# Final combine stage: result loads, residual add and output stores moved to per-unit buffers with a ring of load semaphores, plus an early Silu on ScalarE

A Trainium2 kernel in raw Bass, reviewed for correctness before it was run.

## The reference

~~~python
import numpy as np
import jax
import jax.numpy as jnp
def _softmax(x, axis=-1):
    return jax.nn.softmax(x, axis=axis)
def _gelu(x):
    return jax.nn.gelu(x, approximate=True)
def _silu(x):
    return jax.nn.silu(x)
def _sigmoid(x):
    return jax.nn.sigmoid(x)
def _layernorm(x, axis=-1, eps=1e-05):
    m = jnp.mean(x, axis=axis, keepdims=True)
    v = jnp.var(x, axis=axis, keepdims=True)
    return (x - m) / jnp.sqrt(v + eps)
def _scatter_add(tgt, idx, src, axis=0):
    return tgt.at[idx].add(src)
def _segment_sum(src, seg, n):
    return jax.ops.segment_sum(src, seg, n)
kernel_name = 'mk_metaformer_d1_conv_nhwc512_r4_fe1062'
def setup_inputs(seed: int=0):
    np.random.seed(seed)
    _w = jnp.asarray
    def _rec_inputs():
        import jax
        import jax.numpy as jnp
        _gk = jax.random.key(seed)
        x = -0.000125 + 0.9999 * jax.random.normal(jax.random.fold_in(_gk, 1), (16, 16, 16, 128), jnp.float32)
        return x
    x = _rec_inputs()
    def _L0_conv_setup():
        import jax, jax.numpy as jnp
        import numpy as np
        B, H, W, C = (16, 16, 16, 128)
        DIM, VDIM = (64, 64)
        key = jax.random.key(seed)
        ks = jax.random.split(key, 5)
        s = 0.02
        return {'x': jax.random.normal(ks[0], (B, H, W, C), jnp.float32), 'Wq': jax.random.normal(ks[1], (C, DIM), jnp.float32) * s, 'bq': jnp.zeros((DIM,), jnp.float32), 'Wk': jax.random.normal(ks[2], (C, VDIM), jnp.float32) * s, 'bk': jnp.zeros((VDIM,), jnp.float32), 'Wv': jax.random.normal(ks[3], (C, VDIM), jnp.float32) * s, 'bv': jnp.zeros((VDIM,), jnp.float32), 'Wr': jax.random.normal(ks[4], (DIM, C), jnp.float32) * s, 'br': jnp.zeros((C,), jnp.float32)}
    _L0_conv_all = _L0_conv_setup()
    _L0_conv_in = {k: v for k, v in _L0_conv_all.items() if k in ('Wq', 'bq', 'Wk', 'bk', 'Wv', 'bv', 'Wr', 'br')}
    del _L0_conv_all
    def _L0_ffn_setup():
        import jax, jax.numpy as jnp
        import numpy as np
        NUM_EXPERTS = 8
        TOP_K = 2
        key = jax.random.key(seed)
        ks = jax.random.split(key, 6)
        B, S, D, F, E = (2, 512, 128, 384, NUM_EXPERTS)
        scale = 0.02
        return {'x': jax.random.normal(ks[0], (B, S, D), dtype=jnp.float32), 'Wg': jax.random.normal(ks[1], (D, E), dtype=jnp.float32) * scale, 'W1': jax.random.normal(ks[2], (E, D, F), dtype=jnp.float32) * scale, 'W2': jax.random.normal(ks[3], (E, F, D), dtype=jnp.float32) * scale, 'W3': jax.random.normal(ks[4], (E, D, F), dtype=jnp.float32) * scale, 'b3': jax.random.normal(ks[5], (E, F), dtype=jnp.float32) * scale}
    _L0_ffn_all = _L0_ffn_setup()
    _L0_ffn_in = {k: v for k, v in _L0_ffn_all.items() if k in ('Wg', 'W1', 'W2', 'W3', 'b3')}
    del _L0_ffn_all
    return {'x': x, 'L0_conv_Wq': _L0_conv_in['Wq'], 'L0_conv_bq': _L0_conv_in['bq'], 'L0_conv_Wk': _L0_conv_in['Wk'], 'L0_conv_bk': _L0_conv_in['bk'], 'L0_conv_Wv': _L0_conv_in['Wv'], 'L0_conv_bv': _L0_conv_in['bv'], 'L0_conv_Wr': _L0_conv_in['Wr'], 'L0_conv_br': _L0_conv_in['br'], 'L0_ffn_Wg': _L0_ffn_in['Wg'], 'L0_ffn_W1': _L0_ffn_in['W1'], 'L0_ffn_W2': _L0_ffn_in['W2'], 'L0_ffn_W3': _L0_ffn_in['W3'], 'L0_ffn_b3': _L0_ffn_in['b3']}
def reference(x, L0_conv_Wq, L0_conv_bq, L0_conv_Wk, L0_conv_bk, L0_conv_Wv, L0_conv_bv, L0_conv_Wr, L0_conv_br, L0_ffn_Wg, L0_ffn_W1, L0_ffn_W2, L0_ffn_W3, L0_ffn_b3):
    import jax
    import jax.numpy as jnp
    def _L0_conv_ref(x, Wq, bq, Wk, bk, Wv, bv, Wr, br):
        import jax, jax.numpy as jnp
        import numpy as np
        B, H, W, C = (16, 16, 16, 128)
        DIM, VDIM = (64, 64)
        b, h, w, c = x.shape
        n = h * w
        q = (x @ Wq + bq).reshape(b, n, -1)
        k = (x @ Wk + bk).reshape(b, n, -1)
        v = (x @ Wv + bv).reshape(b, n, -1)
        attention_maps = jax.nn.softmax(k, axis=1)
        attention_vectors = jax.nn.softmax(v, axis=1)
        global_descriptors = jnp.einsum('bnd,bnv->bvd', q, attention_maps)
        out = jnp.einsum('bvd,bnv->bnd', global_descriptors, attention_vectors)
        out = out.reshape(b, h, w, -1)
        return out @ Wr + br
    def _L0_ffn_ref(x, Wg, W1, W2, W3, b3):
        import jax, jax.numpy as jnp
        import numpy as np
        NUM_EXPERTS = 8
        TOP_K = 2
        logits = jnp.einsum('bsd,de->bse', x, Wg)
        top_logits, top_idx = jax.lax.top_k(logits, TOP_K)
        top_w = jax.nn.softmax(top_logits, axis=-1)
        onehot = jax.nn.one_hot(top_idx, NUM_EXPERTS, dtype=x.dtype)
        C = jnp.sum(onehot * top_w[..., None], axis=-2)
        h = jnp.einsum('bsd,edf->bsef', x, W1)
        g = jnp.einsum('bsd,edf->bsef', x, W3) + b3
        act = jax.nn.silu(h) * g
        out = jnp.einsum('bse,bsef,efd->bsd', C, act, W2)
        return out
    def _gn(v, G=32, eps=1e-05):
        B_, H_, W_, C_ = v.shape
        g = v.reshape(B_, H_, W_, G, C_ // G)
        m = jnp.mean(g, axis=(1, 2, 4), keepdims=True)
        s = jnp.var(g, axis=(1, 2, 4), keepdims=True)
        return ((g - m) / jnp.sqrt(s + eps)).reshape(v.shape)
    def _ln_c(v, eps=1e-06):
        m = jnp.mean(v, axis=-1, keepdims=True)
        s = jnp.var(v, axis=-1, keepdims=True)
        return (v - m) / jnp.sqrt(s + eps)
    def _ln_t(v, eps=1e-05):
        m = jnp.mean(v, axis=-1, keepdims=True)
        s = jnp.var(v, axis=-1, keepdims=True)
        return (v - m) / jnp.sqrt(s + eps)
    def _to_tokens(v):
        B_, H_, W_, C_ = v.shape
        return v.reshape(B_, H_ * W_, C_)
    def _from_tokens(t, like):
        return t.reshape(like.shape)
    x = x + _L0_conv_ref(_ln_c(x), L0_conv_Wq, L0_conv_bq, L0_conv_Wk, L0_conv_bk, L0_conv_Wv, L0_conv_bv, L0_conv_Wr, L0_conv_br)
    t = _to_tokens(x)
    t = t + _L0_ffn_ref(_ln_t(t), L0_ffn_Wg, L0_ffn_W1, L0_ffn_W2, L0_ffn_W3, L0_ffn_b3)
    x = _from_tokens(t, x)
    return x
_drawn_inputs = setup_inputs
def setup_inputs(seed=0):
    import zlib
    import numpy as np
    out = dict(_drawn_inputs(seed))
    spreads = {'L0_conv_bq': (0.0, 0.8),
     'L0_conv_bk': (0.0, 0.8),
     'L0_conv_bv': (0.0, 0.8),
     'L0_conv_br': (0.0, 0.1)}
    factors = {'L0_conv_Wq': 8.0,
     'L0_conv_Wk': 8.0,
     'L0_conv_Wv': 8.0,
     'L0_conv_Wr': 8.0,
     'L0_ffn_Wg': 8.0,
     'L0_ffn_W1': 7.884,
     'L0_ffn_W2': 7.832,
     'L0_ffn_W3': 7.863,
     'L0_ffn_b3': 8.0}
    for name, (base, spread) in spreads.items():
        noise = np.random.default_rng([zlib.crc32(name.encode()), seed]).standard_normal(out[name].shape)
        drawn = base * np.exp(spread * noise) if base else spread * noise
        out[name] = jnp.asarray(drawn.astype(out[name].dtype))
    for name, factor in factors.items():
        out[name] = (out[name] * factor).astype(out[name].dtype)
    return out
~~~

## The kernel before

This version passed the check below.

Parts that the change does not touch are left out, as marked.

~~~python
from contextlib import ExitStack
import concourse.bass as bass
from concourse import mybir
F32 = mybir.dt.float32
F32R = mybir.dt.float32r
BF16 = mybir.dt.bfloat16
I32 = mybir.dt.int32
U32 = mybir.dt.uint32
ALU = mybir.AluOpType
ACT = mybir.ActivationFunctionType
AX = mybir.AxisListType
P = 128
LN_C_EPS = 1e-6
LN_T_EPS = 1e-5
def ds(start, size):
    return slice(start, start + size) if isinstance(start, int) else bass.ds(start, size)
class Step:
    def __init__(self, pair, offset):
        self.pair, self.offset = pair, offset
        self.par = offset % 2
        self.half = pair + offset // 2
        self.n = pair * 2 + offset
    def shift(self, k):
        return Step(self.pair, self.offset + k)
class Slot:
    def __init__(self, rnd, offset, ring, tiles):
        self.rnd, self.offset, self.size, self.tiles = rnd, offset, ring, tiles
        self.n = rnd * ring + offset
        self.par = offset % 2
        self.ring = offset % ring
        self.round = rnd + offset // ring
    def shift(self, k):
        return Slot(self.rnd, self.offset + k, self.size, self.tiles)
    def has(self, k):
        return not isinstance(self.n, int) or 0 <= self.n + k < self.tiles
def build(nc, x, Wq, bq, Wk, bk, Wv, bv, Wr, br, Wg, W1, W2, W3, b3, out):
    B, H, W, C = x.shape
    TOK = B * H * W
    NT = TOK // P
    DIM = Wq.shape[1]
    VDIM = Wk.shape[1]
    E, _, F = W1.shape
    TPU = 4
    NU = NT // TPU
    IMG = H * W
    K = 2
    KF = F // P
    REGION = TOK + P
    NS = (K * TOK + E * (P - 1)) // P
    SPARE = NS - K * TOK // P
    LOOPED = NU - 4
    ROW = P + 2
    RING = 8
    DEST, WEIGHT = P, P + 1
    assert IMG == 2 * P and C == P and 2 * DIM == P and 2 * VDIM == P and NU % 2 == 0
    x_tok = x.rearrange("b h w c -> (b h w) c").rearrange("(b p s) c -> p b (s c)", p=P, s=2)
    out_tok = out.rearrange("b h w c -> (b h w) c").rearrange("(b p s) c -> p b (s c)", p=P, s=2)
    sorted_rows = nc.dram_tensor("sorted_rows", [E * REGION + SPARE * P, ROW], F32)
    result_rows = nc.dram_tensor("result_rows", [K * TOK + (E + SPARE) * P, P], F32)
    with ExitStack() as ctx:
        def sb(name, shape, dt=F32):
            return ctx.enter_context(nc.sbuf_tensor(name, shape, dt))
        def sem(name):
            return ctx.enter_context(nc.semaphore(name))
        bank = [ctx.enter_context(nc.psum_tensor(f"bank{i}", [P, 512], F32)) for i in range(8)]
        ident = sb("ident", [P, P])
        earlier = sb("earlier", [P, P], BF16)
        all_ones = sb("all_ones", [P, P], BF16)
        iota_e = sb("iota_e", [P, E])
        iota_ei = sb("iota_ei", [P, E], I32)
        region_i = sb("region_i", [P, E], I32)
        region = sb("region", [P, E])
# ... lines 73 to 92 left out
        x_all = sb("x_all", [P, NT, C])
        x1_all = x_all
        stats = sb("stats", [P, 2, TPU, 6])
        mean_var = sb("mean_var", [P, 2, TPU, 2])
# ... lines 97 to 105 left out
        exps = sb("exps", [P, 2, IMG])
        exp_sum = sb("exp_sum", [P, 2])
        inv_sum = sb("inv_sum", [P, 2])
        probs = [sb(f"probs{i}", [P, 2, IMG]) for i in range(2)]
        pk = sb("pk", [P, TPU, VDIM])
        xk = sb("xk", [P, 2 * VDIM])
        mix = sb("mix", [P, 2 * C])
        row_buf = [sb(f"row_buf{i}", [P, TPU, K, ROW]) for i in range(2)]
        tn_t = sb("tn_t", [P, TPU * P])
        top = sb("top", [P, TPU, 8])
        top_idx = sb("top_idx", [P, TPU, 8], U32)
        chosen = sb("chosen", [P, K, TPU, E])
        member = sb("member", [P, TPU, E], BF16)
        member_sum = sb("member_sum", [P, E], BF16)
        seen = sb("seen", [P, E], BF16)
        gap = sb("gap", [P, TPU])
        gap_exp = sb("gap_exp", [P, TPU])
        gap_den = sb("gap_den", [P, TPU])
        place = sb("place", [P, TPU, E])
        place_of = sb("place_of", [P, K * TPU, E])
        position = [sb(f"position{i}", [P, K * TPU], I32) for i in range(2)]
        count_i = sb("count_i", [1, E], I32)
        count_up = sb("count_up", [1, E], I32)
        tiles_i = sb("tiles_i", [1, E], I32)
        tiles_f = sb("tiles_f", [1, E])
        ends = [sb(f"ends{i}", [1, E]) for i in range(4)]
        past = sb("past", [1, NS, E])
        past_tiles = sb("past_tiles", [1, NS, E])
        slot_e = sb("slot_e", [1, NS])
        slot_first = sb("slot_first", [1, NS])
        slot_in = sb("slot_in", [1, NS])
        slot_base = sb("slot_base", [1, NS])
        slot_row = sb("slot_row", [1, NS], I32)
        slot_expert = sb("slot_expert", [1, NS], I32)
        xs = [sb(f"xs{i}", [P, ROW]) for i in range(RING)]
        xs_hi = [sb(f"xs_hi{i}", [P, P], F32R) for i in range(2)]
        xs_lo = [sb(f"xs_lo{i}", [P, P], F32R) for i in range(2)]
        silu_h = [sb(f"silu_h{i}", [P, F]) for i in range(2)]
        gate = [sb(f"gate{i}", [P, F]) for i in range(2)]
        act_rows = [sb(f"act_rows{i}", [P, F]) for i in range(2)]
        act_hi = [sb(f"act_hi{i}", [P, F], F32R) for i in range(2)]
        act_lo = [sb(f"act_lo{i}", [P, F], F32R) for i in range(2)]
        w_flat = w_all[:].rearrange("p e j f -> p (e j f)")
        UC = TPU * C
        ys = [w_flat[:, 8 * UC + i * P:8 * UC + (i + 1) * P] for i in range(RING)]
        y_parts = [sb(f"y_parts{i}", [P, 2, C]) for i in range(2)]
        y0 = [w_flat[:, (0 + i) * UC:(1 + i) * UC] for i in range(2)]
        y1 = [w_flat[:, (2 + i) * UC:(3 + i) * UC] for i in range(2)]
        half_sum = [w_flat[:, (4 + i) * UC:(5 + i) * UC] for i in range(2)]
        res = [w_flat[:, (6 + i) * UC:(7 + i) * UC] for i in range(2)]
        pool_consts = sem("pool_consts")
        dve_consts = sem("dve_consts")
        kv_in = sem("kv_in")
        small_in = sem("small_in")
        b3_in = sem("b3_in")
        expert_in = sem("expert_in")
        w_hi_ready = sem("w_hi_ready")
        w_lo_ready = sem("w_lo_ready")
        wq_t_ps = sem("wq_t_ps")
        wq_t_sb = sem("wq_t_sb")
        wqr_ps = sem("wqr_ps")
        wqr_sb = sem("wqr_sb")
        x_in = [sem(f"x_in{i}") for i in range(2)]
        rstd_ready = sem("rstd_ready")
        shift_ready = sem("shift_ready")
        x_br_ready = sem("x_br_ready")
        xn_ready = sem("xn_ready")
        xnt_ps = sem("xnt_ps")
# ... lines 174 to 193 left out
        rank_ps = sem("rank_ps")
        rows_ready = sem("rows_ready")
        rows_free = sem("rows_free")
        scattered = [sem(f"scattered{i}") for i in range(2)]
# ... lines 198 to 213 left out
        table_ready = sem("table_ready")
        pads_in = sem("pads_in")
        xs_in = [sem(f"xs_in{i}") for i in range(RING)]
        xst_ps = sem("xst_ps")
        xs_hi_ready = sem("xs_hi_ready")
        xs_lo_ready = sem("xs_lo_ready")
        h_ps = sem("h_ps")
        g_ps = sem("g_ps")
        silu_ready = sem("silu_ready")
        gate_ready = sem("gate_ready")
        act_ready = sem("act_ready")
        actt_ps = sem("actt_ps")
        act_hi_ready = sem("act_hi_ready")
        act_lo_ready = sem("act_lo_ready")
        y_ps = sem("y_ps")
        y_sb = sem("y_sb")
        y_sum = sem("y_sum")
        y_out = [sem(f"y_out{i}") for i in range(RING)]
        y_in = [sem(f"y_in{i}") for i in range(2)]
        half_ready = sem("half_ready")
        res_ready = sem("res_ready")
        out_done = [sem(f"out_done{i}") for i in range(2)]
        POOL_CONSTS = 7
        EXPERT_LOADS = 16 * (2 + KF)
        SCATTERS = K * TPU
        block = ctx.enter_context(nc.Block())
        def at_least(eng, semaphore, value):
            if not (isinstance(value, int) and value <= 0):
                eng.wait_ge(semaphore, value)
        def wait_in_front(eng, own, *waits):
            for semaphore, value in waits:
                eng.wait_ge(semaphore, value)
            eng.sem_inc(own, 1)
        class units:
            @staticmethod
            def has(u):
                return not isinstance(u.n, int) or 0 <= u.n < NU
            @staticmethod
            def upto(n):
                return min(n, NU) if isinstance(n, int) else n
            @staticmethod
            def read(n):
                return [] if isinstance(n, int) and n <= 0 else [(rstd_ready, n), (shift_ready, n)]
        def wait_norms(eng, m):
            if units.has(m.shift(-1)):
                eng.wait_ge(xn_ready, m.n)
            else:
                at_least(eng, tn_ready, m.n - 3)
        def run_units(eng, iteration, first=2):
            for i in range(-2, first):
                iteration(Step(0, i))
            with eng.Fori(1, 1 + LOOPED // 2) as q:
                iteration(Step(q, first - 2))
                iteration(Step(q, first - 1))
            for i in range(first + LOOPED, NU + 1):
                iteration(Step(0, i))
        def run_slots(eng, step, before=None):
            if before is not None:
                before(Slot(0, 0, RING, NS))
            rounds = (NS - 1) // RING
            for o in range(RING):
                step(Slot(0, o, RING, NS))
            with eng.Fori(1, rounds) as q:
                for o in range(RING):
                    step(Slot(q, o, RING, NS))
            for n in range(rounds * RING, NS + 2):
                step(Slot(0, n, RING, NS))
        def load_experts(s, experts, engine):
            back = 0 if isinstance(s.n, int) and s.n == 0 else 4
            ahead = min(RING, NS - s.n) if isinstance(s.n, int) else RING
            _, values = nc.values_load_multi_w_load_instructions(
                slot_expert[0:1, ds(s.n - back, back + ahead)], engines=(engine,), min_val=0, max_val=E - 1,
# ... lines 286 to 289 left out
        def _(sp):
            def load_x(u):
                at_least(sp, x_in[u.par], u.half * 16)
                sp.dma_start(x_all[:, ds(u.n * TPU, TPU), :].rearrange("p (b s) c -> p b (s c)", s=2),
                             x_tok[:, ds(u.n * 2, 2), :]).then_inc(x_in[u.par], 16)
            load_x(Step(0, 0))
            for dst, src in ((wkv[:, 0:VDIM], Wk), (wkv[:, VDIM:P], Wv),
                             (bkv[0:VDIM, :], bk.unsqueeze(1)), (bkv[VDIM:P, :], bv.unsqueeze(1))):
                sp.dma_start(dst, src).then_inc(kv_in, 16)
            for u in range(1, 4):
                load_x(Step(0, u))
            sp.dma_start(w_all[:, :, 0, :], W1.rearrange("e c f -> c e f")).then_inc(expert_in, 16)
            sp.dma_start(w_all[:, :, 1, :], W3.rearrange("e c f -> c e f")).then_inc(expert_in, 16)
            for k in range(KF):
                sp.dma_start(w_all[:, :, 2, k * C:(k + 1) * C],
                             W2[:, k * P:(k + 1) * P, :].rearrange("e p d -> p e d")).then_inc(expert_in, 16)
            with sp.Fori(2, NU // 2) as q:
                load_x(Step(q, 0))
                load_x(Step(q, 1))
            sp.dma_start(b3_all[:].rearrange("p e f -> p (e f)"),
                         b3.rearrange("e f -> (e f)").partition_broadcast(P)).then_inc(b3_in, 16)
            sp.wait_ge(pool_consts, POOL_CONSTS)
            for i in range(SPARE):
                first = E * REGION + i * P
                sp.dma_start(sorted_rows[first:first + P, :], pad_rows[:, E + i, :]).then_inc(pads_in, 16)
            def free_rows(u):
                sp.wait_ge(scattered[u.par], u.half * (16 * SCATTERS) + 16 * SCATTERS)
                sp.sem_inc(rows_free, 1)
            sp.sem_inc(rows_free, 2)
            with sp.Fori(0, NU // 2 - 1) as q:
                free_rows(Step(q, 0))
                free_rows(Step(q, 1))
            sp.wait_ge(count_ready, 1)
            for e in range(E):
                n_rows = sp.value_load(count_i[0:1, e:e + 1], min_val=0, max_val=TOK)
                sp.dma_start(sorted_rows[ds(n_rows + e * REGION, P), :], pad_rows[:, e, :]).then_inc(pads_in, 16)
            sp.wait_ge(pads_in, 16 * (E + SPARE))
            for i in range(2):
                sp.wait_ge(scattered[i], 16 * SCATTERS * (NU // 2))
            sp.wait_ge(table_ready, 1)
            def load_rows(q, b):
                s = q * RING + b
                at_least(sp, y_out[b], q * 16)
                first = sp.value_load(slot_row[0:1, ds(s, 1)], min_val=0, max_val=E * REGION + (SPARE - 1) * P)
                sp.dma_start(xs[b][:], sorted_rows[ds(first, P), :]).then_inc(xs_in[b], 16)
            for b in range(RING):
                load_rows(0, b)
            with sp.Fori(1, NS // RING) as q:
                for b in range(RING):
                    load_rows(q, b)
            for b in range(NS % RING):
                load_rows(NS // RING, b)
            for b in range(RING):
                sp.wait_ge(y_out[b], 16 * ((NS - b + RING - 1) // RING))
            def load_results(u):
                at_least(sp, res_ready, u.n - 1)
                for k, y in ((0, y0), (1, y1)):
                    src = result_rows[ds(u.n * TPU * P + k * TOK, TPU * P), :]
                    sp.dma_start(y[u.par][:].rearrange("p (b m) -> p b m", b=2),
                                 src.rearrange("(b p s) c -> p b (s c)", p=P, s=2)).then_inc(y_in[u.par], 16)
            load_results(Step(0, 0))
            load_results(Step(0, 1))
            with sp.Fori(1, NU // 2) as q:
                load_results(Step(q, 0))
                load_results(Step(q, 1))
        @block.tensor
        def _(pe):
            def weights_product():
                pe.wait_ge(small_in, 16 * 5)
                nc.tensor.transpose(bank[4][0:DIM, 0:P], wq[:], ident[:]).then_inc(wq_t_ps, 1)
                pe.wait_ge(wq_t_sb, 1)
                nc.tensor.matmul(bank[5][:, 0:C], wq_t[:], wr[:], start=True, stop=True).then_inc(wqr_ps, 1)
                pe.wait_ge(bq_wide_ready, 1)
                nc.tensor.matmul(bank[6][:, 0:C], bq_wide[:], wr[:], start=True, stop=True).then_inc(wqr_ps, 1)
            def transpose_xn(u):
                pe.wait_ge(xn_ready, u.n + 1)
                at_least(pe, xnt_sb, u.n)
                for t in range(TPU):
                    last = nc.tensor.transpose(bank[0][:, t * P:(t + 1) * P], xn[u.par][:, t, :], ident[:])
                last.then_inc(xnt_ps, 1)
            def project_kv(u):
                pe.wait_ge(xnt_sb, u.n + 1)
                at_least(pe, exp_done, u.n)
# ... lines 373 to 410 left out
            def route(u):
                pe.wait_ge(tnt_sb, u.n + 1)
                at_least(pe, rows_ready, u.n)
                for t in range(TPU):
                    last = nc.tensor.matmul(bank[6][:, t * E:(t + 1) * E], tn_t[:, t * P:(t + 1) * P], wg[:],
# ... lines 416 to 454 left out
            rank(Step(0, NU - 1))
            pe.wait_ge(rows_ready, NU)
            nc.tensor.matmul(bank[7][:, 0:E], all_ones[:], seen[:], start=True, stop=True).then_inc(counts_ps, 1)
            pe.wait_ge(table_ready, 1)
            pe.wait_ge(w_lo_ready, E)
            def transpose_rows(s):
                at_least(pe, xs_lo_ready, s.n)
                pe.wait_ge(xs_in[s.ring], 16 * s.round + 16)
                nc.tensor.transpose(bank[0][:, 0:P], xs[s.ring][:, 0:P], ident[:]).then_inc(xst_ps, 1)
            def up(s, e):
                if not s.has(1):
# ... lines 466 to 502 left out
        def _(act):
            for dst, src in ((wq[:], Wq), (wr[:], Wr), (bq_col[:], bq.unsqueeze(1)),
                             (br_all[:], br.partition_broadcast(P)), (wg[:], Wg)):
                act.dma_start(dst, src).then_inc(small_in, 16)
            def copy_products():
                act.wait_ge(wq_t_ps, 1)
# ... lines 509 to 540 left out
            def normalise_t(u):
                act.wait_ge(shift_ready, u.n + 4)
                act.wait_ge(rows_free, u.n + 1)
                for t in range(TPU):
                    last = nc.scalar.activation(
                        row_buf[u.par][:, t, :, 0:C],
                        x1_all[:, ds(u.n * TPU + t, 1), :].broadcast_to([P, K, C]),
                        ACT.Identity, bias=shift[:, 1, t:t + 1], scale=rstd[:, 1, t:t + 1])
                last.then_inc(tn_ready, 1)
# ... lines 550 to 561 left out
            def exp_gap(u):
                act.wait_ge(gap_ready, u.n + 1)
                nc.scalar.activation(gap_exp[:], gap[:], ACT.Exp).then_inc(gap_exp_ready, 1)
            def iteration(i):
                new, old = i.shift(1), i.shift(-1)
# ... lines 567 to 572 left out
                if units.has(old):
                    normalise_t(old)
                if units.has(i):
                    copy_xk(i)
                first = isinstance(i.n, int) and i.n == -1
                if first:
                    normalise_x(i.shift(2))
                    copy_products()
                if units.has(new):
                    exp_kv(new)
                if units.has(old):
                    copy_tnt(old)
                if units.has(i.shift(2)) and not first:
                    normalise_x(i.shift(2))
                if units.has(i):
                    round_weights(i)
            run_units(act, iteration)
            exp_gap(Step(0, NU - 1))
            def copy_rows_t(s):
                act.wait_ge(xst_ps, s.n + 1)
                at_least(act, g_ps, s.n - 1)
                at_least(act, xs_lo_ready, s.n - 1)
                nc.scalar.activation(xs_hi[s.par][:], bank[0][:, 0:P], ACT.Copy).then_inc(xs_hi_ready, 1)
            def silu(s):
                act.wait_ge(h_ps, s.n + 1)
                at_least(act, act_ready, s.n - 1)
                nc.scalar.activation(silu_h[s.par][:], bank[1 + s.par][:, 0:F], ACT.Silu).then_inc(silu_ready, 1)
            def copy_act_t(s):
                act.wait_ge(actt_ps, s.n + 1)
                at_least(act, y_ps, s.n - 1)
                nc.scalar.activation(act_hi[s.par][:], bank[5 + s.par][:, 0:F], ACT.Copy).then_inc(act_hi_ready, 1)
            def scale_result(s):
                act.wait_ge(y_ps, s.n + 1)
                at_least(act, y_sum, s.n - 1)
                nc.scalar.activation(y_parts[s.par][:].rearrange("p a c -> p (a c)"),
                                     bank[7][:, 0:2 * C], ACT.Copy,
                                     scale=xs[s.ring][:, WEIGHT:WEIGHT + 1]).then_inc(y_sb, 1)
            def step(s):
                if s.has(1):
                    copy_rows_t(s.shift(1))
                if s.has(0):
                    silu(s)
                if s.has(-1):
                    copy_act_t(s.shift(-1))
                if s.has(-2):
                    scale_result(s.shift(-2))
            run_slots(act, step, copy_rows_t)
            def store(u):
                act.wait_ge(res_ready, u.n + 1)
                act.dma_start(out_tok[:, ds(u.n * 2, 2), :],
                              res[u.par][:].rearrange("p (b m) -> p b m", b=2)).then_inc(out_done[u.par], 16)
            with act.Fori(0, NU // 2) as q:
                store(Step(q, 0))
                store(Step(q, 1))
            for i in range(2):
                act.wait_ge(out_done[i], 16 * (NU // 2))
        @block.vector
        def _(dve):
            nc.vector.memset(eps[:, 0], LN_C_EPS)
            nc.vector.memset(eps[:, 1], LN_T_EPS)
            nc.vector.memset(power[:], -0.5)
            nc.vector.memset(mean_var[:], 0.0)
            nc.vector.memset(seen[:], 0.0)
            nc.vector.memset(all_ones[:], 1.0).then_inc(dve_consts, 1)
            dve.wait_ge(pool_consts, POOL_CONSTS)
            nc.vector.tensor_copy(iota_e[:], iota_ei[:])
            nc.vector.tensor_copy(region[:], region_i[:])
            nc.vector.tensor_copy(iota_s[:], iota_si[:]).then_inc(dve_consts, 1)
            def after(ins, semaphore, value):
                ins.then_inc(semaphore, 1)
                dve.wait_ge(semaphore, value)
            def stats_of_x(u):
                wait_in_front(dve, waited_dve, (x_in[u.par], u.half * 16 + 16))
                for t in range(TPU):
                    last = nc.vector.bn_stats(stats[:, 0, t, :],
# ... lines 648 to 653 left out
            def stats_of_x1(u):
                wait_in_front(dve, waited_dve, (x1_ready, u.n + 1))
                for t in range(TPU):
                    last = nc.vector.bn_stats(stats[:, 1, t, :],
                                              x1_all[:, ds(u.n * TPU + t, 1), :].rearrange("p a c -> p (a c)"))
                last.then_inc(bn_t_steps, 1)
                wait_in_front(dve, waited_dve, (bn_t_steps, u.n * 2 + 1), *units.read(u.n + 3))
# ... lines 661 to 668 left out
            def add_br(u):
                dve.wait_ge(xn_ready, u.n + 1)
                nc.vector.tensor_tensor(x1_all[:, ds(u.n * TPU, TPU), :], x_all[:, ds(u.n * TPU, TPU), :],
                                        br_all[:].unsqueeze(1).broadcast_to([P, TPU, C]),
                                        ALU.add).then_inc(x_br_ready, 1)
            def add_mix_bias(u):
                dve.wait_ge(mix_ps, u.n + 1)
                at_least(dve, attn_ps, u.n)
                nc.vector.tensor_tensor(mix[VDIM:P, :].rearrange("p (m c) -> p m c", m=2),
                                        bank[3][VDIM:P, P:P + 2 * C].rearrange("p (m c) -> p m c", m=2),
                                        bqr[VDIM:P, :].unsqueeze(1).broadcast_to([VDIM, 2, C]),
                                        ALU.add).then_inc(mix_sb, 1)
            def max_kv(u):
                dve.wait_ge(kv_ps, u.n + 1)
                after(nc.vector.tensor_reduce(col_max[:], bank[1][:].rearrange("p (m n) -> p m n", m=2), AX.X,
                                              ALU.max), max_steps, u.n * 2 + 1)
                after(nc.vector.tensor_scalar(neg_max[:], col_max[:], bkv[:, 0:1], -1.0, ALU.add, ALU.mult),
                      max_steps, u.n * 2 + 2)
                nc.vector.tensor_scalar(exp_bias[:], neg_max[:], bkv[:, 0:1], None, ALU.add).then_inc(kv_bias, 1)
            def normalise_probs(u):
                dve.wait_ge(exp_done, u.n + 1)
# ... lines 690 to 694 left out
            def add_x(u):
                dve.wait_ge(attn_ps, u.n + 1)
                dve.wait_ge(x_br_ready, u.n + 1)
                nc.vector.tensor_tensor(x1_all[:, ds(u.n * TPU, TPU), :],
                                        bank[4][:].rearrange("p (t c) -> p t c", t=TPU),
                                        x1_all[:, ds(u.n * TPU, TPU), :], ALU.add).then_inc(x1_ready, 1)
            def choose(u):
                wait_in_front(dve, waited_dve, (logits_ps, u.n + 1))
# ... lines 703 to 709 left out
                after(nc.vector.tensor_tensor(
                    chosen[:], iota_e[:].unsqueeze(1).unsqueeze(1).broadcast_to([P, K, TPU, E]),
                    top_idx[:, :, 0:K].rearrange("p t k -> p k t").unsqueeze(3).broadcast_to([P, K, TPU, E]),
                    ALU.is_equal), pick_steps, u.n * 3 + 3)
                nc.vector.tensor_tensor(member[:], chosen[:, 0], chosen[:, 1], ALU.add).then_inc(member_ready, 1)
            def split_weights(u):
                dve.wait_ge(w_hi_ready, u.n * 2 + 2)
# ... lines 717 to 724 left out
            def weigh_and_place(u):
# ... lines 726 to 740 left out
                with nc.allow_low_precision("whole numbers below 2^24, and sums of up to four ones"):
                    nc.vector.tensor_reduce(position[u.par][:], place_of[:], AX.X, ALU.add)
                    after(nc.vector.tensor_reduce(member_sum[:], member[:].rearrange("p t e -> p e t"), AX.X, ALU.add),
                          place_steps, u.n * 3 + 3)
                nc.vector.tensor_tensor(seen[:], seen[:], member_sum[:], ALU.add).then_inc(rows_ready, 1)
            def iteration(i):
                new, old = i.shift(1), i.shift(-1)
# ... lines 748 to 779 left out
            nc.vector.tensor_copy(count_i[:], bank[7][0:1, 0:E]).then_inc(count_ready, 1)
            link(nc.vector.tensor_scalar(count_up[:], bank[7][0:1, 0:E], float(P - 1), None, ALU.add))
            link(nc.vector.tensor_single_scalar(tiles_i[:], count_up[:], P.bit_length() - 1, ALU.arith_shift_right))
            link(nc.vector.tensor_copy(tiles_f[:], tiles_i[:]))
            run = tiles_f
            for i in range(E.bit_length() - 1):
                d = 1 << i
                nc.vector.tensor_copy(ends[i][:, 0:d], run[:, 0:d])
                link(nc.vector.tensor_tensor(ends[i][:, d:E], run[:, d:E], run[:, 0:E - d], ALU.add))
                run = ends[i]
            link(nc.vector.tensor_tensor(past[:], run[:].unsqueeze(1).broadcast_to([1, NS, E]),
                                         iota_s[:].unsqueeze(2).broadcast_to([1, NS, E]), ALU.is_le))
            nc.vector.tensor_reduce(slot_e[:], past[:], AX.X, ALU.add)
            link(nc.vector.tensor_tensor(past_tiles[:], past[:], tiles_f[:].unsqueeze(1).broadcast_to([1, NS, E]),
                                         ALU.mult))
            nc.vector.tensor_scalar(slot_expert[:], slot_e[:], float(E - 1), None, ALU.min)
            link(nc.vector.tensor_reduce(slot_first[:], past_tiles[:], AX.X, ALU.add))
            link(nc.vector.tensor_tensor(slot_in[:], iota_s[:], slot_first[:], ALU.subtract))
            link(nc.vector.tensor_scalar(slot_base[:], slot_e[:], float(REGION), None, ALU.mult))
            nc.vector.scalar_tensor_tensor(out=slot_row[:], in0=slot_in[:], scalar=float(P), in1=slot_base[:],
                                           op0=ALU.mult, op1=ALU.add).then_inc(table_ready, 1)
            dve.wait_ge(table_ready, 1)
            dve.wait_ge(b3_in, 16)
            def add_b3(s, e):
                dve.wait_ge(g_ps, s.n + 1)
                nc.vector.tensor_tensor(gate[s.par][:], bank[3 + s.par][:, 0:F],
                                        b3_all[:, ds(e, 1), :].rearrange("p a f -> p (a f)"),
                                        ALU.add).then_inc(gate_ready, 1)
            def gated(s):
                dve.wait_ge(gate_ready, s.n + 1)
# ... lines 810 to 819 left out
                dve.wait_ge(act_hi_ready, s.n + 1)
                at_least(dve, y_ps, s.n - 1)
                nc.vector.tensor_tensor(act_lo[s.par][:], bank[5 + s.par][:, 0:F], act_hi[s.par][:].bitcast(F32),
                                        ALU.subtract).then_inc(act_lo_ready, 1)
            dve_experts = {}
            def step(s):
                if s.has(0):
                    if s.ring == 0:
                        load_experts(s, dve_experts, mybir.EngineType.DVE)
                if s.has(1):
                    split_rows(s.shift(1))
                if s.has(0):
                    add_b3(s, dve_experts[s.offset])
                    gated(s)
                if s.has(-1):
                    split_act(s.shift(-1))
            run_slots(dve, step, split_rows)
            def combine(u):
                dve.wait_ge(y_in[u.par], u.half * 32 + 32)
                nc.vector.tensor_tensor(half_sum[u.par][:], y0[u.par][:], y1[u.par][:], ALU.add).then_inc(half_ready, 1)
                dve.wait_ge(half_ready, u.n + 1)
                at_least(dve, out_done[u.par], u.half * 16)
                nc.vector.tensor_tensor(res[u.par][:], half_sum[u.par][:],
                                        x1_all[:, ds(u.n * TPU, TPU), :].rearrange("p t c -> p (t c)"),
                                        ALU.add).then_inc(res_ready, 1)
            combine(Step(0, 0))
            combine(Step(0, 1))
            with dve.Fori(1, NU // 2) as q:
                combine(Step(q, 0))
                combine(Step(q, 1))
        @block.gpsimd
        def _(pool):
            nc.gpsimd.memset(ident[:], 0.0)
            nc.gpsimd.memset(earlier[:], 1.0)
            nc.gpsimd.memset(pad_rows[:], 0.0).then_inc(pool_steps, 1)
            pool.wait_ge(pool_steps, 1)
            nc.gpsimd.affine_select(out=ident[:], in_=ident[:], compare_op=ALU.not_equal, fill=1.0, base=0,
                                    pattern=[[-1, P]], channel_multiplier=1).then_inc(pool_consts, 1)
            nc.gpsimd.affine_select(out=earlier[:], in_=earlier[:], compare_op=ALU.is_gt, fill=0.0, base=0,
                                    pattern=[[1, P]], channel_multiplier=-1).then_inc(pool_consts, 1)
            nc.gpsimd.iota(iota_ei[:], [[1, E]], base=0, channel_multiplier=0).then_inc(pool_consts, 1)
            nc.gpsimd.iota(region_i[:], [[REGION, E]], base=0, channel_multiplier=0).then_inc(pool_consts, 1)
            nc.gpsimd.iota(dest_ids[:].rearrange("p (b s) k -> p b s k", s=2), [[2 * P, NT // 2], [1, 2], [TOK, K]],
                           base=0, channel_multiplier=2).then_inc(pool_consts, 1)
            nc.gpsimd.iota(iota_si[:], [[1, NS]], base=0, channel_multiplier=0).then_inc(pool_consts, 1)
            nc.gpsimd.iota(pad_rows[:].bitcast(I32)[:, :, DEST], [[P, E + SPARE]], base=K * TOK,
                           channel_multiplier=1).then_inc(pool_consts, 1)
            def scatter_rows(u):
                wait_in_front(pool, waited_pool, (tn_ready, u.n + 1), (rows_ready, u.n + 1))
                for k in range(K):
                    for t in range(TPU):
# ... lines 871 to 875 left out
            def find_rstd(m):
# ... lines 877 to 880 left out
                wait_norms(pool, m)
                nc.gpsimd.tensor_tensor(var_eps[:], mean_var[:, :, :, 1], eps[:], ALU.add).then_inc(power_steps, 1)
                pool.wait_ge(power_steps, m.n + 1)
                nc.gpsimd.tensor_tensor(rstd[:], var_eps[:], power[:], ALU.pow).then_inc(rstd_ready, 1)
# ... lines 885 to 889 left out
            run_units(pool, iteration)
            scatter_rows(Step(0, NU - 1))
            def scatter_results(s):
                pool.wait_ge(y_sb, s.n + 1)
                at_least(pool, y_out[s.ring], s.round * 16)
                nc.gpsimd.tensor_tensor(ys[s.ring][:], y_parts[s.par][:, 0, :], y_parts[s.par][:, 1, :],
                                        ALU.add).then_inc(y_sum, 1)
                wait_in_front(pool, waited_pool, (y_sum, s.n + 1))
                nc.gpsimd.indirect_dma_start(
                    out=result_rows.ap(),
                    out_offset=bass.IndirectOffsetOnAxis(ap=xs[s.ring][:].bitcast(I32)[:, DEST:DEST + 1], axis=0),
                    in_=ys[s.ring][:], in_offset=None).then_inc(y_out[s.ring], 16)
            for o in range(RING):
                scatter_results(Slot(0, o, RING, NS))
            with pool.Fori(1, NS // RING) as q:
                for o in range(RING):
                    scatter_results(Slot(q, o, RING, NS))
            for n in range(NS // RING * RING, NS):
                scatter_results(Slot(0, n, RING, NS))
INPUTS = ("x", "L0_conv_Wq", "L0_conv_bq", "L0_conv_Wk", "L0_conv_bk", "L0_conv_Wv", "L0_conv_bv", "L0_conv_Wr",
          "L0_conv_br", "L0_ffn_Wg", "L0_ffn_W1", "L0_ffn_W2", "L0_ffn_W3", "L0_ffn_b3")
def kernel(**inputs):
    import numpy as np
    import concourse.bacc as bacc
    from concourse.bass_utils import run_bass_kernel_spmd
    nc = bacc.Bacc("TRN2", target_bir_lowering=False, num_devices=1)
    arrays, args = {}, []
    for name in INPUTS:
        a = np.ascontiguousarray(inputs[name])
        arrays[f"{name}_dram"] = a
        args.append(nc.dram_tensor(f"{name}_dram", a.shape, mybir.dt.from_np(a.dtype), kind="ExternalInput").ap())
    out = nc.dram_tensor("out_dram", inputs["x"].shape, F32, kind="ExternalOutput").ap()
# ... lines 922 to 925 left out
~~~

## The change

The last stage loads the two expert results of every token, adds them to the residual and stores the output. The change gives each of the eight units its own pair of 512-column buffers inside the spent weight staging area `w_all`, so loads no longer wait for earlier units to be combined, and both adds run in place. Each of the two loads of a unit gets its own semaphore in a ring of four, so the residual add can start when the first has landed. ScalarE also runs one tiny Silu before the expert loop, so that the activation table is loaded while the engine would otherwise wait.

~~~diff
--- before.py
+++ after.py
@@ -50,8 +50,9 @@
     SPARE = NS - K * TOK // P
     LOOPED = NU - 4
     ROW = P + 2
     RING = 8
+    LAST_RING = 4
     DEST, WEIGHT = P, P + 1
     assert IMG == 2 * P and C == P and 2 * DIM == P and 2 * VDIM == P and NU % 2 == 0
     x_tok = x.rearrange("b h w c -> (b h w) c").rearrange("(b p s) c -> p b (s c)", p=P, s=2)
     out_tok = out.rearrange("b h w c -> (b h w) c").rearrange("(b p s) c -> p b (s c)", p=P, s=2)
@@ -120,8 +121,9 @@
         seen = sb("seen", [P, E], BF16)
         gap = sb("gap", [P, TPU])
         gap_exp = sb("gap_exp", [P, TPU])
         gap_den = sb("gap_den", [P, TPU])
+        warm = sb("warm", [1, 1])
         place = sb("place", [P, TPU, E])
         place_of = sb("place_of", [P, K * TPU, E])
         position = [sb(f"position{i}", [P, K * TPU], I32) for i in range(2)]
         count_i = sb("count_i", [1, E], I32)
@@ -146,14 +148,12 @@
         act_hi = [sb(f"act_hi{i}", [P, F], F32R) for i in range(2)]
         act_lo = [sb(f"act_lo{i}", [P, F], F32R) for i in range(2)]
         w_flat = w_all[:].rearrange("p e j f -> p (e j f)")
         UC = TPU * C
-        ys = [w_flat[:, 8 * UC + i * P:8 * UC + (i + 1) * P] for i in range(RING)]
+        both = w_flat[:, 0:NU * K * UC]
+        ys = [w_flat[:, NU * K * UC + i * P:NU * K * UC + (i + 1) * P] for i in range(RING)]
+        assert NU * K * UC + RING * P <= E * 3 * F
         y_parts = [sb(f"y_parts{i}", [P, 2, C]) for i in range(2)]
-        y0 = [w_flat[:, (0 + i) * UC:(1 + i) * UC] for i in range(2)]
-        y1 = [w_flat[:, (2 + i) * UC:(3 + i) * UC] for i in range(2)]
-        half_sum = [w_flat[:, (4 + i) * UC:(5 + i) * UC] for i in range(2)]
-        res = [w_flat[:, (6 + i) * UC:(7 + i) * UC] for i in range(2)]
         pool_consts = sem("pool_consts")
         dve_consts = sem("dve_consts")
         kv_in = sem("kv_in")
         small_in = sem("small_in")
@@ -228,12 +228,12 @@
         y_ps = sem("y_ps")
         y_sb = sem("y_sb")
         y_sum = sem("y_sum")
         y_out = [sem(f"y_out{i}") for i in range(RING)]
-        y_in = [sem(f"y_in{i}") for i in range(2)]
+        y_in = [[sem(f"y_in{i}_{k}") for k in range(K)] for i in range(LAST_RING)]
         half_ready = sem("half_ready")
         res_ready = sem("res_ready")
-        out_done = [sem(f"out_done{i}") for i in range(2)]
+        out_done = sem("out_done")
         POOL_CONSTS = 7
         EXPERT_LOADS = 16 * (2 + KF)
         SCATTERS = K * TPU
         block = ctx.enter_context(nc.Block())
@@ -341,18 +341,18 @@
                 load_rows(NS // RING, b)
             for b in range(RING):
                 sp.wait_ge(y_out[b], 16 * ((NS - b + RING - 1) // RING))
             def load_results(u):
-                at_least(sp, res_ready, u.n - 1)
-                for k, y in ((0, y0), (1, y1)):
+                for k in range(K):
+                    at_least(sp, y_in[u.ring][k], u.round * 16)
                     src = result_rows[ds(u.n * TPU * P + k * TOK, TPU * P), :]
-                    sp.dma_start(y[u.par][:].rearrange("p (b m) -> p b m", b=2),
-                                 src.rearrange("(b p s) c -> p b (s c)", p=P, s=2)).then_inc(y_in[u.par], 16)
-            load_results(Step(0, 0))
-            load_results(Step(0, 1))
-            with sp.Fori(1, NU // 2) as q:
-                load_results(Step(q, 0))
-                load_results(Step(q, 1))
+                    sp.dma_start(both[:, ds((u.n * K + k) * UC, UC)].rearrange("p (b m) -> p b m", b=2),
+                                 src.rearrange("(b p s) c -> p b (s c)", p=P, s=2)).then_inc(y_in[u.ring][k], 16)
+            for o in range(LAST_RING):
+                load_results(Slot(0, o, LAST_RING, NU))
+            with sp.Fori(1, NU // LAST_RING) as q:
+                for o in range(LAST_RING):
+                    load_results(Slot(q, o, LAST_RING, NU))
         @block.tensor
         def _(pe):
             def weights_product():
                 pe.wait_ge(small_in, 16 * 5)
@@ -587,8 +587,10 @@
                 if units.has(i):
                     round_weights(i)
             run_units(act, iteration)
             exp_gap(Step(0, NU - 1))
+            act.wait_ge(rows_ready, NU)
+            nc.scalar.activation(warm[:], gap_exp[0:1, 0:1], ACT.Silu)
             def copy_rows_t(s):
                 act.wait_ge(xst_ps, s.n + 1)
                 at_least(act, g_ps, s.n - 1)
                 at_least(act, xs_lo_ready, s.n - 1)
@@ -619,14 +621,14 @@
             run_slots(act, step, copy_rows_t)
             def store(u):
                 act.wait_ge(res_ready, u.n + 1)
                 act.dma_start(out_tok[:, ds(u.n * 2, 2), :],
-                              res[u.par][:].rearrange("p (b m) -> p b m", b=2)).then_inc(out_done[u.par], 16)
+                              both[:, ds((u.n * K + 1) * UC, UC)].rearrange("p (b m) -> p b m", b=2)
+                              ).then_inc(out_done, 16)
             with act.Fori(0, NU // 2) as q:
                 store(Step(q, 0))
                 store(Step(q, 1))
-            for i in range(2):
-                act.wait_ge(out_done[i], 16 * (NU // 2))
+            act.wait_ge(out_done, 16 * NU)
         @block.vector
         def _(dve):
             nc.vector.memset(eps[:, 0], LN_C_EPS)
             nc.vector.memset(eps[:, 1], LN_T_EPS)
@@ -834,20 +836,18 @@
                 if s.has(-1):
                     split_act(s.shift(-1))
             run_slots(dve, step, split_rows)
             def combine(u):
-                dve.wait_ge(y_in[u.par], u.half * 32 + 32)
-                nc.vector.tensor_tensor(half_sum[u.par][:], y0[u.par][:], y1[u.par][:], ALU.add).then_inc(half_ready, 1)
+                x1 = x1_all[:, ds(u.n * TPU, TPU), :].rearrange("p t c -> p (t c)")
+                first, second = [both[:, ds((u.n * K + k) * UC, UC)] for k in range(K)]
+                dve.wait_ge(y_in[u.ring][0], u.round * 16 + 16)
+                nc.vector.tensor_tensor(first, first, x1, ALU.add).then_inc(half_ready, 1)
+                dve.wait_ge(y_in[u.ring][1], u.round * 16 + 16)
                 dve.wait_ge(half_ready, u.n + 1)
-                at_least(dve, out_done[u.par], u.half * 16)
-                nc.vector.tensor_tensor(res[u.par][:], half_sum[u.par][:],
-                                        x1_all[:, ds(u.n * TPU, TPU), :].rearrange("p t c -> p (t c)"),
-                                        ALU.add).then_inc(res_ready, 1)
-            combine(Step(0, 0))
-            combine(Step(0, 1))
-            with dve.Fori(1, NU // 2) as q:
-                combine(Step(q, 0))
-                combine(Step(q, 1))
+                nc.vector.tensor_tensor(second, first, second, ALU.add).then_inc(res_ready, 1)
+            with dve.Fori(0, NU // LAST_RING) as q:
+                for o in range(LAST_RING):
+                    combine(Slot(q, o, LAST_RING, NU))
         @block.gpsimd
         def _(pool):
             nc.gpsimd.memset(ident[:], 0.0)
             nc.gpsimd.memset(earlier[:], 1.0)
~~~

## The check

The check is the build for the chip, then a run in the instruction-level simulator with its race detector on. The run must end, and the outputs must be finite and agree with the reference within bounds. The ways it can end:

A. it passes
B. a data race: two accesses to the same memory (SBUF, PSUM or DRAM) that nothing orders, a PSUM bank conflict among them
C. a semaphore race: a wait that different increments can meet, or an increment or clear that is not ordered with a wait and can change what the wait sees
D. deadlock or hang: instructions wait on each other for ever, whether the build finds the cycle, the simulator stops, or the run times out
E. NaN or inf turns up in an output or on the way
F. wrong values: finite, but they differ from the reference by more than the check allows
G. a read of memory that was never written or still holds another tile's data, or an access out of bounds
H. the build refuses the kernel: no space, an operand or instruction that the hardware rules do not allow, or a check of the builder such as low-precision accumulation
I. the chip stops the program with an error

## The review, before the run

Sizes: TOK = 4096, NT = 32, NU = 8, K = 2, UC = 512, E = 8, F = 384, NS = 71, RING = 8, LAST_RING = 4.

**Space in `w_all`.** `w_flat` has 8·3·384 = 9216 columns. `both` takes 0 to 8192, and `ys` takes 8192 + 8·128 = 9216, so the assert holds with equality. `ys` and `both` are disjoint. A late scatter that reads `ys` cannot meet a result load.

**Earlier readers of `w_all`.** This place deserves the least trust, because experts 5 to 7 were not overwritten before and `ys` now lies in expert 7.
- The readers are the weight rounding and split on ScalarE and VectorE. PE passes `pe.wait_ge(w_lo_ready, E)` before its first slot, and the split itself waits on `w_hi_ready`.
- Pool writes `ys` only after `y_sb`, which follows `y_ps`, which follows that PE wait. SP writes `both` only after all `y_out` counts, which come later still.
- The old `ys` overwrote experts 3 and 4 during the slot loop, so live weights cannot be stored there. Experts 5 to 7 are treated alike.

**Load semaphores.** Each `y_in[ring][k]` receives two DMAs, for u = ring and u = ring + 4.
- SP issues the second only after `at_least(sp, y_in[u.ring][k], u.round * 16)`, that is, at 16. Two loads never share one semaphore in flight.
- VectorE waits for 16 in trip 0 and 32 in trip 1 through `u.round * 16 + 16`. No partial count from another DMA can meet either wait.
- `x_in` already uses this pattern.
- SP makes four prologue slots and one trip of `Fori(1, 2)`. VectorE makes two trips of four. Both cover units 0 to 7.

**Combine.**
- The first add writes `first` in place with identical access patterns and increments `half_ready`.
- The second waits for `y_in[u.ring][1]` and `half_ready >= u.n + 1`, so the read after write on the same engine is ordered.
- Buffers are never reused, so dropping the `res_ready` wait on SP and the `out_done` wait on VectorE exposes nothing.
- `x1_all` was finished by VectorE in the unit phase and is only read here.

**Store.** ScalarE waits for `res_ready >= u.n + 1` and sends columns `(u.n * K + 1) * UC`, which is `second`. All eight stores share `out_done`. The only wait is for 16·8 = 128, the full total, so a partial count cannot satisfy it.

**Indices and layout.** The largest start is (7·2 + 1)·512 = 7680, which ends at 8192. The loads use the `(b p s) c -> p b (s c)` layout that `x_tok` and `out_tok` use, so columns match `x1`. Run-time offsets on both sides of a DMA already occur in `load_x`.

**DRAM.** SP still waits for every `y_out` (nine slots for rings 0 to 6, eight for ring 7) before it reads `result_rows`.

**Silu warm-up.**
- ScalarE wrote `gap_exp` in `exp_gap(Step(0, NU - 1))`. `act.wait_ge(rows_ready, NU)` waits for the last routing step on VectorE, which consumes that exponential, so the read is ordered and the data finite.
- Everything that step needs from ScalarE (`normalise_t`, `copy_tnt`, `round_weights`, `exp_gap`) is issued earlier, so there is no cycle.
- `rows_ready` reaches exactly 8, and PE already waits for that value.
- `warm` is never read and adds one word per partition.

**Numerics and build.** The sum becomes (y0 + x1) + y1, a rounding-level change. The kernel gains five semaphores net. The leftover risks are an alias of `w_all` in lines not shown, the one-trip loop, and three run-time operands in one VectorE add.

Chances: A 91%, B 3%, C 1%, D 1%, E 0.5%, F 1%, G 0.5%, H 1.5%, I 0.5%.

Forecast: A

## The result

The version passed the check.

## Why

The run shows that the build accepted the kernel and that the simulator found no race, hang or bad value. The reasons below come from the code.

**Loads against combine.** Unit `u` loads into columns `(u.n * K + k) * UC`, a range no other unit touches. With eight units, `both` ends at 8·2·512 = 8192. VectorE reads after `dve.wait_ge(y_in[u.ring][0], u.round * 16 + 16)` and the same wait for index 1.

Each semaphore counts two loads, for units `ring` and `ring + 4`. SP issues the second only after `at_least(sp, y_in[u.ring][k], u.round * 16)`, which is 16 in its one loop trip. So 16 means the first load and 32 the second.

A likely slip is one semaphore for both loads of a unit, as the old code had for each parity, with the new early wait for 16. The two loads of a unit could then fill that count together while the first was still incomplete. The page "DMA: Bandwidth & Descriptors" of the Trainium skill describes that fault. The old code avoided it by waiting for the full 32 of a unit, with SP's `res_ready` wait holding back the next loads on that semaphore. Leaving out SP's reuse wait would mix units `ring` and `ring + 4` in the same way.

**The two adds in place.** The first add rewrites `first`, and the second reads it on the same engine. `dve.wait_ge(half_ready, u.n + 1)` orders them. Without that wait, the second add could read `first` before the new value lands, since queue order alone does not make a read after write safe on VectorE. Each output range is identical to one input range, so no element is overwritten before it is needed elsewhere.

**Dropped waits.** The old `res_ready` wait on SP and the `out_done` wait on VectorE protected buffers shared by parity. Those buffers are gone, and each unit's pair is loaded once. Had the buffers stayed at two or four units, dropping either wait would have let a load or an add overwrite data still in use.

**Stores.** ScalarE waits for `res_ready` at `u.n + 1` and stores the `k = 1` half, which the second add wrote. Eight stores share `out_done`, but its only wait is the total, `16 * NU` = 128. A wait for an intermediate value would have been open to partial counts.

**`ys` in expert 7.** `ys` moved from columns 4096–5120 to 8192–9216. PE passes `pe.wait_ge(w_lo_ready, E)` before its first slot, and Pool's first write to `ys` follows `y_sb`. The result loads follow SP's waits on every `y_out`, so `result_rows` is complete and no scatter still reads `ys`. If `ys` had stayed at its old place, it would have lain inside `both`. Those final `y_out` waits would still separate the two uses in time.

**Early Silu.** It reads `gap_exp`, which ScalarE wrote just before. `act.wait_ge(rows_ready, NU)` stands between them and waits for VectorE's last routing step. Without a wait, this would be an unordered read after write on ScalarE.

**Not settled.** The body that consumes `gap_exp` and the full code of the weight split are left out above, so those two links are read from the waits around them. No timing is shown: whether the early Silu or the early loads save time is not run. The slips described here are not run either.

## On a chip

The pass does not show behaviour under real DMA completion timing, where a semaphore rises by parts as engines finish; the DMA page of the Trainium skill describes this, and for the result loads the code meets it with one load in flight per semaphore and a wait for the full count. Whether the early Silu moves the activation-table load off the critical path is left open, since no timing and no chip run is shown.

## The review in hindsight

The forecast was right. The step that decided it was the count on the load semaphores: "SP issues the second only after `at_least(sp, y_in[u.ring][k], u.round * 16)`, that is, at 16." That rules out a mixed count at either wait. The unique column ranges then make the two dropped waits unnecessary. The check of `out_done` against its full total closed the store side.

One link was weaker than it sounded. "Experts 5 to 7 are treated alike" extends what the old version proved about experts 3 and 4, rather than quoting a reader of `w_all`. The firmer argument stands beside it: the `w_lo_ready` wait for all eight experts precedes every write to `ys`.

The review also said `x1_all` was finished earlier without naming the wait. That is `(x1_ready, u.n + 1)` in `stats_of_x1`, which VectorE itself passes before the combine stage.

## What to carry to other kernels

When a change splits one wait for the total of two DMAs into two earlier waits, check that each DMA has its own semaphore, and that a semaphore used again is waited on for the earlier DMA's full count before the next DMA is issued. When reuse waits are dropped, count the buffer ranges over all trips and confirm that none is written for a second unit. For a semaphore shared by many DMAs in flight, check that every wait on it is for the full total, or that the DMAs it does not count are held back until the counted ones have been waited for in full.
